# A change to a kernel

A Trainium2 kernel in raw Bass. Each change is traced through the code before it is run; then its result is given, and at the end why.

## The inputs

The reference program's inputs, by name, type and shape:

~~~text
L0_attn_x: float32 [2, 1024, 128]
L0_attn_Wq: float32 [128, 128]
L0_attn_bq: float32 [128]
L0_attn_Wk: float32 [128, 128]
L0_attn_bk: float32 [128]
L0_attn_Wv: float32 [128, 128]
L0_attn_bv: float32 [128]
L0_attn_Wo: float32 [128, 128]
L0_attn_bo: float32 [128]
L0_attn_attn_scale: float32 [1]
L0_ffn_gate_weight: float32 [32, 128]
L0_ffn_e_score_correction_bias: float32 [32]
L0_ffn_experts_gate_up: float32 [32, 128, 128]
L0_ffn_experts_down: float32 [32, 128, 64]
L0_ffn_shared_gate_w: float32 [128, 128]
L0_ffn_shared_up_w: float32 [128, 128]
L0_ffn_shared_down_w: float32 [128, 128]
~~~

## The kernel

This version passes the check below. Parts that the changes do not touch are left out, as marked.

~~~python
import concourse.bass as bass
from concourse import mybir
from concourse.alu_op_type import AluOpType as ALU
from contextlib import ExitStack
P = 128
B, T, C = 2, 1024, 128
HEADS, D = 16, 8
CHUNK = 64
E, I, TOP_K = 32, 64, 6
N_GROUP, TOPK_GROUP = 8, 4
ROUTE_SCALE = 2.5
EPS = 1e-5
BANK = 512
NTOK = B * T
NT = NTOK // P
NC = NTOK // BANK
KT = T // P
HG = 4
GPB = HEADS // HG
NG = B * GPB
STRIP = P // HG
NS = 3
NPAIR = E // 2
WIDE_G = N_GROUP + 8 - TOPK_GROUP
WIDE_E = E + 8 - TOP_K
NU = NPAIR + 1
ROWS_QK = 48
MROW = 96
K_MAX = 72
K_EXP = MROW + 3
ONES = float.fromhex("0x1.007f000000000p+0")
def max_units():
    units = []
    for qt in range(KT - 1, -1, -1):
        n = T - P * qt
        for part, (k0, m) in enumerate([(P * qt, min(n, BANK)), (P * qt + BANK, n - BANK)]):
            if m <= 0:
                continue
            per = BANK // m if BANK % m == 0 else 1
            for j in range(0, HG, per):
                units.append(([(j + a, qt, k0, m, a * m) for a in range(per)], m, part))
    return units
def exp_units():
    units = []
    for kt in range(KT - 1, -1, -1):
        n = P * (kt + 1)
        if n > BANK:
            per, stride = 1, 2 * BANK
        elif 2 * n > BANK:
            per, stride = 2, BANK
        else:
            per, stride = 4, n
        units += [(kt, j, per, stride) for j in range(0, HG, per)]
    return units
MAXU, EXPU = max_units(), exp_units()
NM = len(MAXU) + 1
NE = len(EXPU)
EXPS_UP_TO = {kt: sum(u[0] >= kt for u in EXPU) for kt in range(KT)}
PIECE = 256
PIECES = [(kt, c0) for kt in range(KT - 1, -1, -1) for c0 in range(0, P * (kt + 1), PIECE)]
NV = len(PIECES)
PIECES_UP_TO = {kt: sum(p[0] >= kt for p in PIECES) for kt in range(KT)}
UPPER_DONE = PIECES_UP_TO[KT // 2]
HALF = KT // 2
PLACE = {kt: ((KT - 1 - kt) % 2, 0) if kt >= HALF else ((HALF - 1 - kt) // 2, (HALF - 1 - kt) % 2 * BANK)
         for kt in range(KT)}
PLACE_FROM = {kt: (0, kt + 2) if kt >= HALF else (0, HALF + 1 - PLACE[kt][0]) for kt in range(KT - 2)}
PLACE_FROM.update({KT - 1: (-1, HALF - 2), KT - 2: (-1, 0)})
QUAD = 4
TAIL = ([("out", 0, t) for t in range(QUAD)] + [("turn", 0, 0), ("proj", 0, 0)]
        + [("out", 1, t) for t in range(QUAD)] + [("turn", 1, 0), ("x1T", 0, 0), ("proj", 1, 0), ("logit", 0, 0),
                                                  ("x1T", 1, 0), ("logit", 1, 0), ("comb", 0, 0), ("comb", 1, 0)])
COMB = TAIL.index(("comb", 0, 0))
TAIL_AT = dict(zip([*range(1, 15), 19, 21, 31, 32], range(len(TAIL))))
NORM_AT = (8, 15)
ROUTER_AT, ROUTER_SLICES = 22, 8
LAST = -3e38
def attention_order():
    ev, mm, vv = ([(g, n) for g in range(NG) for n in range(k)] for k in (NE, NM, NV))
    hop, rows_latency, load = 240, 5500, 6000
    LEAD = 1.5
# ... lines 82 to 89 left out
    def run_act(until):
        nonlocal act
        while act_todo:
            what, g, n, ready, cost = min(act_todo, key=lambda a: max(a[3], act))
            start = max(ready, act)
            if start > until:
                return
            act_todo.remove((what, g, n, ready, cost))
            act = start + cost
            act_order.append((what, g, n))
            {"x": x_done, "c": copied, "t": {}}[what][g, n] = act + hop
    def ready_e():
        k = i["e"]
        g, n = ev[k]
        kt = EXPU[n][0]
        out = max(m_done.get((g, NM - 1), 1e18) + rows_latency, x_done.get(ev[k - 2], 1e18) if k >= 2 else 0)
        pg, pk = PLACE_FROM[kt]
        if g + pg >= 0:
            pg += g
            out = max(out, v_done.get((pg, PIECES_UP_TO[pk] - 1), 1e18) - 300)
        return out
    def ready_m():
        k = i["m"]
        g, n = mm[k]
        if k / NM - i["e"] / NE > LEAD and i["e"] < len(ev):
            return 1e18
        out = m_done.get(mm[k - 2], 1e18) if k >= 2 else 0
        if n == NM - 1:
            out = max(out, m_done[g, n - 1] + 2 * hop)
        if g >= NS:
            out = max(out, e_done.get((g - NS, NE - 1), 1e18) + load)
        return out
    def ready_v():
        g, n = vv[i["v"]]
        kt, c0 = PIECES[n]
        out = x_done.get((g, EXPS_UP_TO[kt] - 1), 1e18) + (1200 if n + 1 == PIECES_UP_TO[kt] else 0)
        if kt == KT - 1:
            out = max(out, copied.get((g - 1, c0 // BANK), 1e18))
        return out
    def ready_t():
        return tail_ready if i["m"] == len(mm) else 1e18
    while any(i[k] < len(s) for k, s in streams.items()):
        run_act(t)
        ready = [(f(), rank, k) for rank, (k, f, s) in enumerate(
            (("t", ready_t, tt), ("m", ready_m, mm), ("e", ready_e, ev), ("v", ready_v, vv))) if i[k] < len(s)]
# ... lines 135 to 183 left out
def build(nc, a, out):
    f32, bf16, f32r = mybir.dt.float32, mybir.dt.bfloat16, mybir.dt.float32r
    ACT, AX = mybir.ActivationFunctionType, mybir.AxisListType
    ctx = ExitStack()
    with ctx:
        def sb(name, shape, dt):
            return ctx.enter_context(nc.sbuf_tensor(name, shape, dt))
        def sem(name):
            return ctx.enter_context(nc.semaphore(name))
# ... lines 193 to 202 left out
        w_raw = sb("w_raw", [P, 2, 3 * P], f32)
        w_hi, w_lo = (sb(n, [P, NU, 3 * P], f32r) for n in ("w_hi", "w_lo"))
        x = sb("x", [P, NT, C], f32)
        Vg = sb("Vg", [P, 2, KT, HG, STRIP], f32)
        rows_q = sb("rows_q", [P, NS, HG * T], bf16)
        rows_k = sb("rows_k", [P, NS, HG * T], bf16)
        mx = sb("mx", [P, 2, HG, KT], f32)
        mh = sb("mh", [HG * KT, 3, P], bf16)
        mr = sb("mr", [HG * KT, P], f32)
        oT = sb("oT", [P, NG, T], f32)
        rec = sb("rec", [P, 2, HEADS], f32)
        stats = sb("stats", [P, NT, 6], f32)
        mv = sb("mv", [P, NT, 2], f32)
        ve, half, rstd = (sb(n, [P, NT], f32) for n in ("ve", "half", "rstd"))
        csum, cs2 = sb("csum", [P, KT], f32), sb("cs2", [P, KT], f32)
        with ExitStack() as early:
            def first(name, shape, dt):
                return early.enter_context(nc.sbuf_tensor(name, shape, dt))
            xT, V = first("xT", [P, NTOK], f32), first("V", [P, NT, C], f32)
            wq, wk, wv, bvr = (first(n, [P, C], f32) for n in ("wq", "wk", "wv", "bvr"))
            first("filler", [P, 4 * C], f32)
            probs = first("probs", [P, 2, HG * T], f32)
        x1hi, x1lo = (sb(n, [P, NTOK], f32r) for n in ("x1hi", "x1lo"))
        att, attT = (sb(n, [P, QUAD * C], f32) for n in ("att", "attT"))
        sg, au, hh, moT = (sb(n, [P, 2, BANK], f32) for n in ("sg", "au", "hh", "moT"))
        hhi, hlo = (sb(n, [P, 2, BANK], f32r) for n in ("hhi", "hlo"))
        yy = sb("yy", [P, 2, QUAD, C], f32)
        q32 = oT[:, 0, :].rearrange("p (s n) -> p s n", s=2)
        r32 = oT[:, 1, :].rearrange("p (s n) -> p s n", s=2)
        parts = oT[:, 2:8, :].rearrange("p a b -> p (a b)").bitcast(bf16).rearrange("p (s h n) -> p s h n", h=3,
                                                                                    n=BANK)
        work = oT[:, 0:GPB, :].rearrange("p a b -> p (a b)")
        at = [0]
        def piece_of(n):
            at[0] += n
            return work[:, at[0] - n:at[0]]
        sc, sfc, comb, ex = (piece_of(KT * E) for _ in range(4))
        comb3 = comb.rearrange("p (t e) -> p t e", e=E)
        gs, g_rest = (piece_of(KT * WIDE_G).rearrange("p (t g) -> p t g", g=WIDE_G) for _ in range(2))
        msk, rest = (piece_of(KT * WIDE_E).rearrange("p (t e) -> p t e", e=WIDE_E) for _ in range(2))
        keep = piece_of(KT * N_GROUP).rearrange("p (t g) -> p t g", g=N_GROUP)
        g8, m8 = (piece_of(KT * 8).rearrange("p (t k) -> p t k", k=8) for _ in range(2))
        combT = rows_q[0:E, NS - 1, :].bitcast(f32)
        comb_rows = rows_k[:, NS - 1, :].bitcast(f32).rearrange("p (s t) -> p s t", t=BANK)
        CB = HG * T // 2 // BANK
        ps = ctx.enter_context(nc.psum_tensor("ps", [P, 8 * BANK], f32))
        def bank(n, cols=BANK, at=0):
            return ps[:, n * BANK + at:n * BANK + at + cols]
        wq_loaded = sem("wq_loaded")
        proj_loaded = sem("proj_loaded")
        xT_loaded = [sem(f"xT_loaded_{n}") for n in range(NC)]
        ones_set = sem("ones_set")
        attn_consts_loaded = sem("attn_consts_loaded")
        tail_consts_loaded = sem("tail_consts_loaded")
        comb_stored = [sem(f"comb_stored_{n}") for n in range(NC)]
        comb_rows_loaded = [sem(f"comb_rows_loaded_{n}") for n in range(CB)]
        unit_loaded = [sem("unit_loaded_0"), sem("unit_loaded_1")]
        bq_scaled = sem("bq_scaled")
        proj_done = sem("proj_done")
        proj_copied = sem("proj_copied")
        split_steps = sem("split_steps")
        parts_ready = sem("parts_ready")
        parts_stored = [sem("parts_stored_0"), sem("parts_stored_1")]
        v_projected = sem("v_projected")
# ... lines 267 to 300 left out
        comb_by_expert = sem("comb_by_expert")
        gates_ready, ups_ready = sem("gates_ready"), sem("ups_ready")
        silu_ready = sem("silu_ready")
        gated_ready = sem("gated_ready")
        hidden_ready = sem("hidden_ready")
        hidden_high = sem("hidden_high")
        hidden_low = sem("hidden_low")
        down_done = sem("down_done")
        sum_copied = sem("sum_copied")
        sum_by_token = sem("sum_by_token")
        y_summed = sem("y_summed")
        y_ready = sem("y_ready")
        squares_masked = sem("squares_masked")
        out_stored = [sem("out_stored_0"), sem("out_stored_1")]
        tail_read = [sem("tail_read_6"), sem("tail_read_7")]
        scr = a["scratch"]
        def pairs(i):
            return i - (i + NU - 1) // NU
        def wait_read(eng, i):
            if i % NU:
                eng.wait_ge(gated_ready, pairs(i + 1))
            else:
                eng.wait_ge(hidden_ready, i + 1)
        TOP = 6 + NM % 2
        FIRST_BANKS = (6, 7, 0, 1)
        def max_bank(g, n):
            return FIRST_BANKS[n % len(FIRST_BANKS)] if g == 0 else 6 + n % 2
        ACC, BACK = 6, 7
        BACK_AT = {34: 0, 39: 1, 55: 2}
        SUM_AT = {at + 2: n for at, n in BACK_AT.items()}
        STORE_AT = {at + 9: n for at, n in SUM_AT.items() if n < NC - 2}
        ROOT_AT = {NORM_AT[0] + 1: (2, 2 * QUAD), NORM_AT[1] + 1: (3, 3 * QUAD),
                   **{at + 2: (4 + n, QUAD * n) for at, n in SUM_AT.items()}, NC * NU: (7, 3 * QUAD)}
        def tail_bank(b, k):
            which = k % 2 if b == 0 else 1
            return tail_read[which], bank(6 + which)
        def tail_count(b, k):
            return k // 2 + 1 if b == 0 else len(TAIL) // 2 + k + 1
        def wait_step(eng, b, k):
            eng.wait_ge(tail_bank(b, k)[0], tail_count(b, k))
        pe_order, act_order, masks_before, _ = attention_order()
        block = ctx.enter_context(nc.Block())
        @block.sync
        def _(sp):
            def load_chunk(n):
                sp.dma_start(xT[:, n * BANK:(n + 1) * BANK],
                             a["xT"][:, n * BANK:(n + 1) * BANK]).then_inc(xT_loaded[n], 16)
# ... lines 348 to 360 left out
            def load_rows(g):
# ... lines 362 to 364 left out
                s = g % NS
                for which, dst, reps in ((0, rows_q, None), (1, rows_k, 3)):
                    part = scr[which, b, :, r, :].rearrange("h (d j) t -> h d (j t)", d=D)
                    if reps is None:
# ... lines 369 to 372 left out
                    for at, n, src in spans:
                        sp.dma_start(dst[at:at + n, s, :], src).then_inc(rows_loaded[s], 16)
            for n in range(2 * NC):
                q_or_k, n4 = n % 2, n // 2
# ... lines 377 to 392 left out
            def load_unit(u):
                if u >= 2:
                    sp.wait_ge(unit_split_steps, 2 * (u - 1))
                sp.dma_start(w_raw[:, u % 2, :], a["unitT"][:, u, :]).then_inc(unit_loaded[u % 2], 16)
            def store_max(g):
                s = g % NS
                sp.wait_ge(max_split, g + 1)
                for h in range(3):
                    sp.dma_start(rows_q[MROW + h:MROW + h + 1, s, :], mh[:, h, :]).then_inc(max_rows_loaded[s], 16)
            def store_output(n):
                sp.wait_ge(y_ready, QUAD * (n + 1))
                sp.dma_start(out[n * BANK:(n + 1) * BANK, :].rearrange("(t p) c -> p t c", p=P),
                             yy[:, n % 2, :, :]).then_inc(out_stored[n % 2], 16)
# ... lines 406 to 416 left out
            for n in range(NC):
                sp.wait_ge(comb_stored[n], 16)
                for u in range(NPAIR):
# ... lines 420 to 425 left out
                    for e in range(2):
                        sp.dma_start(comb_rows[e * I:(e + 1) * I, p % CB, :],
                                     a["weights"][2 * u + e:2 * u + e + 1, n * BANK:(n + 1) * BANK]
                                     .to_broadcast([I, BANK])).then_inc(comb_rows_loaded[p % CB], 16)
            store_output(NC - 2)
            store_output(NC - 1)
# ... lines 432 to 434 left out
        def _(pool):
            for s in range(1, NS):
                pool.memset(rows_q[0:MROW, s, :].bitcast(f32), 0.0).then_inc(slots_cleared, 1)
                pool.memset(rows_k[0:MROW, s, :].bitcast(f32), 0.0).then_inc(slots_cleared, 1)
                pool.wait_ge(slots_cleared, 3 * s - 1)
                pool.memset(rows_k[MROW:P, s, :].bitcast(f32), ONES).then_inc(slots_cleared, 1)
                pool.wait_ge(slots_cleared, 3 * s)
            pool.memset(half[:, :], -0.5).then_inc(consts_set, 1)
# ... lines 443 to 446 left out
            def values(g):
                pool.wait_ge(v_ready, 2 * (g // GPB + 1))
                if g >= 2:
                    pool.wait_ge(values_used, NV * (g - 1))
                c0 = (g % GPB) * STRIP
                src = V[:, (g // GPB) * KT:(g // GPB + 1) * KT, c0:c0 + STRIP]
                pool.tensor_copy(Vg[:, g % 2, :, :, 0:D],
                                 src.rearrange("p k (j d) -> p k j d", d=D)).then_inc(values_ready, 1)
                pool.wait_ge(values_ready, g + 1)
            def mask(g, kt):
                pool.wait_ge(exps_ready, NE * g + EXPS_UP_TO[kt])
                slot, c = PLACE[kt]
                v = probs[:, slot, :].rearrange("p (j t) -> p j t", j=HG)
                first_chunk = v[0:CHUNK, :, c + kt * P:c + (kt + 1) * P].rearrange("p j (c t) -> p j c t", c=2)
                second_chunk = v[CHUNK:P, :, c + kt * P + CHUNK:c + (kt + 1) * P]
# ... lines 462 to 468 left out
            def split_unit(u):
                pool.wait_ge(unit_loaded[u % 2], 16 * (u // 2 + 1))
                pool.tensor_copy(w_hi[:, u, :], w_raw[:, u % 2, :]).then_inc(unit_split_steps, 1)
                pool.wait_ge(unit_split_steps, 2 * u + 1)
                pool.tensor_tensor(w_lo[:, u, :], w_raw[:, u % 2, :], w_hi[:, u, :],
                                   ALU.subtract).then_inc(unit_split_steps, 1)
                pool.wait_ge(unit_split_steps, 2 * u + 2)
            def root(n, at, k):
                pool.wait_ge(var_ready, n + 1)
                pool.tensor_tensor(rstd[:, at:at + k], ve[:, at:at + k], half[:, at:at + k],
                                   ALU.pow).then_inc(rstd_ready, 1)
                pool.wait_ge(rstd_ready, n + 1)
            values(0)
            pool.wait_ge(tail_consts_loaded, 16 * 5)
            pool.tensor_tensor(x[:, :, :], x[:, :, :], bob[:, :].unsqueeze(1).to_broadcast([P, NT, C]),
                               ALU.add).then_inc(x_biased, 1)
            pool.wait_ge(x_biased, 1)
            u = 0
            for g in range(NG):
                for kt in range(KT - 1, -1, -1):
                    mask(g, kt)
                    for q in range(2):
                        if KT * g + KT - kt == masks_before[q]:
                            root(q, q * QUAD, QUAD)
                    if kt == KT - 2 and g + 1 < NG:
                        values(g + 1)
                    if kt in (6, 5, 4) and u < NU:
                        split_unit(u)
                        u += 1
            def low_part(i):
                pool.wait_ge(hidden_high, i + 1)
                if i >= 2:
                    pool.wait_ge(down_done, i - 1)
                pool.tensor_tensor(hlo[:, i % 2, :], hh[:, i % 2, :], hhi[:, i % 2, :],
                                   ALU.subtract).then_inc(hidden_low, 1)
            for i in range(NC * NU):
                if i in ROOT_AT:
                    n, at_ = ROOT_AT[i]
                    root(n, at_, QUAD)
                low_part(i)
            root(*ROOT_AT[NC * NU], QUAD)
        @block.scalar
        def _(act):
            act.wait_ge(proj_loaded, 64)
            act.activation(bqs[:, :], bq[:, :], ACT.Copy, scale=scale[:, 0:1]).then_inc(bq_scaled, 1)
            act.wait_ge(bq_scaled, 1)
            for n in range(2 * NC):
                act.wait_ge(proj_done, n + 1)
                if n >= 2:
                    act.wait_ge(parts_ready, n - 1)
                how = dict(scale=scale[:, 0:1], bias=bqs[:, 0:1]) if n % 2 == 0 else dict(bias=bk[:, 0:1])
                act.activation(q32[:, n % 2, :], bank(n % 2), ACT.Identity, **how).then_inc(proj_copied, 1)
                act.activation(parts[:, n, 0, :], bank(n % 2), ACT.Identity, **how).then_inc(proj_copied, 1)
            for n in range(NC):
                act.wait_ge(v_projected, n + 1)
                act.copy(V[:, 4 * n:4 * n + 4, :], bank(2 + n).rearrange("p (t c) -> p t c", c=C)).then_inc(v_ready, 1)
            def exponentials(g, n):
                kt, j, per, stride = EXPU[n]
# ... lines 527 to 529 left out
                if g + pg >= 0:
                    act.wait_ge(values_used, NV * (g + pg) + PIECES_UP_TO[pk])
                slot, c = PLACE[kt]
                src = ps[:, (n % 2) * 2 * BANK:(n % 2 + 1) * 2 * BANK]
                if per > 1:
                    src = src[:, 0:per * stride].rearrange("p (j n) -> p j n", j=per)[:, :, 0:cols]
                    dst = probs[:, slot, :].rearrange("p (j n) -> p j n", j=HG)[:, j:j + per, c:c + cols]
                else:
                    src = src[:, 0:cols]
                    dst = probs[:, slot, j * T + c:j * T + c + cols]
                act.activation(dst, src, ACT.Exp).then_inc(exps_ready, 1)
            def copy_output(g, h):
                act.wait_ge(values_used, NV * g + (UPPER_DONE if h else NV))
                act.copy(oT[:, g, h * BANK:(h + 1) * BANK], bank(4 + h)).then_inc(output_copied[h], 1)
            def tail_step(b, k):
                kind, q, _ = TAIL[k]
                n, (o, src) = 2 * b + q, tail_bank(b, k)
                if kind == "turn":
                    act.wait_ge(out_by_channel, n + 1)
                    act.copy(attT[:, :], src).then_inc(o, 1)
                elif kind == "x1T":
                    act.wait_ge(x1_by_channel, n + 1)
                    if n == 0:
                        act.wait_ge(values_ready, NG)
                    act.copy(x1hi[:, n * BANK:(n + 1) * BANK], src).then_inc(x1_high, 1)
                elif kind == "logit":
                    act.wait_ge(logits_ready, n + 1)
                    if n == 2:
                        act.wait_ge(comb_ready, 1)
                    first, second = ex[:, 0:QUAD * E], ex[:, QUAD * E:]
                    if q == 0:
                        act.copy(first, src[:, 0:QUAD * E]).then_inc(o, 1)
                    else:
                        act.activation(second, src[:, 0:QUAD * E], ACT.Exp, scale=-1.0).then_inc(o, 1)
                        k0 = TAIL.index(("logit", 0, 0))
                        act.wait_ge(tail_bank(b, k0)[0], tail_count(b, k0))
                        act.activation(first, first, ACT.Exp, scale=-1.0).then_inc(first_exps, 1)
                elif kind == "comb":
                    act.wait_ge(comb_by_expert, n + 1)
                    cols = slice(n * BANK, (n + 1) * BANK)
                    act.copy(combT[:, cols], src[0:E, :]).then_inc(o, 1)
                    act.wait_ge(o, tail_count(b, k))
                    act.dma_start(a["weights"][:, cols], combT[:, cols]).then_inc(comb_stored[n], 16)
            for kind, g, n in act_order:
                if kind == "x":
                    exponentials(g, n)
                elif kind == "c":
                    copy_output(g, n)
                else:
                    tail_step(g, n)
            def expert_sum(n):
                act.wait_ge(down_done, NU * (n + 1))
                if n >= 2:
                    act.wait_ge(sum_by_token, n - 1)
                act.copy(moT[:, n % 2, :], bank(ACC)).then_inc(sum_copied, 1)
            def high_part(i):
                act.wait_ge(hidden_ready, i + 1)
                if i >= 2:
                    act.wait_ge(down_done, i - 1)
                act.copy(hhi[:, i % 2, :], hh[:, i % 2, :]).then_inc(hidden_high, 1)
            for i in range(NC * NU + 1):
                if i >= NU and i % NU == 2:
                    expert_sum(i // NU - 1)
                if i - 1 in TAIL_AT:
                    tail_step(1, TAIL_AT[i - 1])
                if i < NC * NU:
                    act.wait_ge(gates_ready, i + 1)
                    if i >= 2:
                        wait_read(act, i - 2)
                    act.activation(sg[:, i % 2, :], bank(i % 2), ACT.Silu).then_inc(silu_ready, 1)
                if COMB + i < len(TAIL):
                    tail_step(0, COMB + i)
                if i >= 1:
                    high_part(i - 1)
            expert_sum(NC - 1)
        @block.vector
        def _(dve):
            dve.memset(ones[:, :], 1.0).then_inc(ones_set, 1)
            dve.memset(rows_q[0:MROW, 0, :].bitcast(f32), 0.0).then_inc(slot0_cleared, 1)
            dve.memset(rows_k[0:MROW, 0, :].bitcast(f32), 0.0).then_inc(slot0_cleared, 1)
            dve.memset(rows_k[MROW:P, 0, :].bitcast(f32), ONES).then_inc(slot0_cleared, 1)
            for n in range(2 * NC):
                s = n % 2
                dve.wait_ge(proj_copied, 2 * n + 2)
                dve.tensor_tensor(r32[:, s, :], q32[:, s, :], parts[:, n, 0, :], ALU.subtract).then_inc(split_steps, 1)
                dve.wait_ge(split_steps, 2 * n + 1)
                dve.tensor_copy(parts[:, n, 1, :], r32[:, s, :]).then_inc(split_steps, 1)
                dve.wait_ge(split_steps, 2 * n + 2)
                dve.tensor_tensor(parts[:, n, 2, :], r32[:, s, :], parts[:, n, 1, :],
                                  ALU.subtract).then_inc(parts_ready, 1)
            def maxima(g):
                for n, (cells, m, part) in enumerate(MAXU):
                    j, qt = cells[0][:2]
                    per = len(cells)
                    dve.wait_ge(max_scores, NM * g + n + 1)
                    src = bank(max_bank(g, n), per * m).rearrange("p (j m) -> p j m", j=per)
                    dve.tensor_reduce(mx[:, part, j:j + per, qt], src, AX.X, ALU.max).then_inc(max_read, 1)
                wide = KT - BANK // P
# ... lines 628 to 630 left out
                if g >= 1:
                    dve.wait_ge(max_rows_loaded[(g - 1) % NS], 48 * ((g - 1) // NS + 1))
                top = bank(TOP, P)[0:HG * KT, :]
                dve.wait_ge(max_scores, NM * (g + 1))
                dve.tensor_scalar(mh[:, 0, :], top, -1.0, None, ALU.mult).then_inc(max_split_steps, 1)
# ... lines 636 to 650 left out
            def steps_before(n):
                steps[0] += n
                return steps[0] - n
            def output(b, k):
# ... lines 655 to 659 left out
                dve.wait_ge(sums_inverted, t + 1)
                if i == 0 and t:
                    dve.wait_ge(out_by_channel, 2 * b + q)
                if t == 0:
# ... lines 664 to 667 left out
            def residual(b, k):
                n, (done, src) = 2 * b + TAIL[k][1], tail_bank(b, k)
                dve.wait_ge(projected, n + 1)
                quad = x[:, QUAD * n:QUAD * (n + 1), :]
                dve.tensor_tensor(quad, src.rearrange("p (t c) -> p t c", c=C), quad, ALU.add).then_inc(done, 1)
            def statistics(b, k):
                n, (done, _) = 2 * b + TAIL[k][1], tail_bank(b, k)
                dve.wait_ge(done, tail_count(b, k))
                for t in range(QUAD * n, QUAD * (n + 1)):
                    dve.bn_stats(stats[:, t, :], x[:, t, :]).then_inc(stats_ready, 1)
            def aggregate(n, before):
                dve.wait_ge(stats_ready, before + QUAD)
                for t in range(QUAD * n, QUAD * (n + 1)):
                    dve.bn_aggr(mv[:, t, :], stats[:, t, :]).then_inc(moments_ready, 1)
                dve.wait_ge(moments_ready, before + QUAD)
                quad = slice(QUAD * n, QUAD * (n + 1))
                dve.tensor_scalar(ve[:, quad], mv[:, quad, 1], EPS, None, ALU.add).then_inc(var_ready, 1)
            def first_norm(n, before):
                dve.wait_ge(rstd_ready, before + 1)
                for t in range(QUAD * n, QUAD * (n + 1)):
                    dve.tensor_scalar(x[:, t, :], x[:, t, :], mv[:, t, 0:1], rstd[:, t:t + 1],
                                      ALU.subtract, ALU.mult).then_inc(x1_normed, 1)
            def x1_low(b, k):
                n, (done, src) = 2 * b + TAIL[k][1], tail_bank(b, k)
                dve.wait_ge(x1_high, n + 1)
                cols = slice(n * BANK, (n + 1) * BANK)
                dve.tensor_tensor(x1lo[:, cols], src, x1hi[:, cols], ALU.subtract).then_inc(done, 1)
# ... lines 695 to 763 left out
            def tail(b, at):
                k = TAIL_AT.get(at - 1)
                if k is not None and TAIL[k][0] == "out":
                    output(b, k)
                elif k is not None and TAIL[k][0] == "proj":
                    residual(b, k)
                elif k is not None and TAIL[k][0] == "x1T":
                    x1_low(b, k)
                for q, first_at in enumerate(NORM_AT):
# ... lines 773 to 784 left out
            def second_sum(n):
                dve.wait_ge(sum_by_token, n + 1)
                if n >= 2:
                    dve.wait_ge(out_stored[n % 2], 16 * (n // 2))
                dve.tensor_tensor(yy[:, n % 2, :, :], bank(BACK).rearrange("p (t c) -> p t c", c=C),
                                  x[:, QUAD * n:QUAD * (n + 1), :], ALU.add).then_inc(y_summed, 1)
            def second_norm(n, step):
                if step == 0:
                    second_sum(n)
                elif step == 1:
                    dve.wait_ge(y_summed, n + 1)
                    for t in range(QUAD * n, QUAD * (n + 1)):
                        dve.bn_stats(stats[:, t, :], yy[:, n % 2, t % QUAD, :]).then_inc(stats_ready, 1)
                elif step == 2:
                    aggregate(n, QUAD * (4 + n))
                else:
                    dve.wait_ge(rstd_ready, (4 + n) + 1)
                    for t in range(QUAD * n, QUAD * (n + 1)):
                        y = yy[:, n % 2, t % QUAD, :]
                        dve.tensor_scalar(y, y, mv[:, t, 0:1], rstd[:, t:t + 1], ALU.subtract,
                                          ALU.mult).then_inc(y_ready, 1)
            for i in range(NC * NU):
                n, u = i // NU, i % NU
                if i < ROUTER_AT + ROUTER_SLICES:
                    tail(1, i)
                for first_at, m in SUM_AT.items():
                    if i - first_at in (0, 1, 2, 4):
                        second_norm(m, i - first_at)
                dve.wait_ge(silu_ready, i + 1)
                dve.wait_ge(ups_ready, i + 1)
                if i >= 2:
                    dve.wait_ge(hidden_low, i - 1)
                if u:
                    dve.tensor_tensor(au[:, i % 2, :], bank(2 + i % 2), sg[:, i % 2, :],
                                      ALU.mult).then_inc(gated_ready, 1)
                    dve.wait_ge(gated_ready, pairs(i + 1))
                    p = NPAIR * n + u - 1
                    dve.wait_ge(comb_rows_loaded[p % CB], 32 * (p // CB + 1))
                    dve.tensor_tensor(hh[:, i % 2, :], comb_rows[:, p % CB, :], au[:, i % 2, :],
                                      ALU.mult).then_inc(hidden_ready, 1)
                else:
                    dve.tensor_tensor(hh[:, i % 2, :], bank(2 + i % 2), sg[:, i % 2, :],
                                      ALU.mult).then_inc(hidden_ready, 1)
            for step in (0, 1, 2, 4):
                second_norm(NC - 1, step)
        @block.tensor
        def _(pe):
            pe.wait_ge(wq_loaded, 16)
            for n in range(2 * NC):
                if n == 1:
                    pe.wait_ge(proj_loaded, 64)
                if n % 2 == 0:
                    pe.wait_ge(xT_loaded[n // 2], 16)
                if n >= 2:
                    pe.wait_ge(proj_copied, 2 * (n - 1))
                n4 = n // 2
                pe.matmul(bank(n % 2), (wq, wk)[n % 2][:, :], xT[:, n4 * BANK:(n4 + 1) * BANK],
                          start=True, stop=True).then_inc(proj_done, 1)
            pe.wait_ge(attn_consts_loaded, 16 * 5)
            pe.wait_ge(ones_set, 1)
            for n in range(NC):
                for t in range(4):
                    tt = 4 * n + t
                    pe.matmul(bank(2 + n, P, t * P), xT[:, tt * P:(tt + 1) * P], wv[:, :],
                              start=True, stop=False)
                    mm = pe.matmul(bank(2 + n, P, t * P), ones[0:1, :], bvr[0:1, :], start=False, stop=True)
                mm.then_inc(v_projected, 1)
            def max_unit(g, n):
                s = g % NS
                if n == 0:
                    pe.wait_ge(rows_loaded[s], 96 * (g // NS + 1))
                if g == 0 and n == 2:
                    pe.wait_ge(proj_copied, 4 * NC)
                turn = len(FIRST_BANKS) if g == 0 else 2
                if n >= turn and n < NM - 1:
                    pe.wait_ge(max_read, (NM - 1) * g + n + 1 - turn)
                elif g >= 1 and n == 0:
                    pe.wait_ge(max_read, (NM - 1) * g)
                elif g >= 1:
                    pe.wait_ge(max_split_steps, 3 * g - 1)
                if n == NM - 1:
                    pe.wait_ge(max_joined, g + 1)
                    pe.transpose(bank(TOP, P)[0:HG * KT, :], mx[:, 0, :, :].rearrange("p j q -> p (j q)"),
                                 ident[:, :]).then_inc(max_scores, 1)
                    return
                cells, _, part = MAXU[n]
                for j, qt, k0, m, at in cells:
                    q = rows_q[0:K_MAX, s, j * T + qt * P:j * T + (qt + 1) * P]
                    mm = pe.matmul(bank(max_bank(g, n), m, at), q, rows_k[0:K_MAX, s, j * T + k0:j * T + k0 + m],
                                   start=True, stop=part == 1)
                    if part == 0:
                        mm = pe.matmul(bank(max_bank(g, n), P, at), identb[:, :], mask_qk[:, :], start=False,
                                       stop=True)
                mm.then_inc(max_scores, 1)
            def exp_unit(g, n):
                s = g % NS
                kt, j0, per, stride = EXPU[n]
                if n == 0:
                    pe.wait_ge(rows_loaded[s], 96 * (g // NS + 1))
                    pe.wait_ge(max_rows_loaded[s], 48 * (g // NS + 1))
                if g == 0 and n == 1:
                    pe.wait_ge(v_ready, NC)
                if NE * g + n >= 2:
                    pe.wait_ge(exps_ready, NE * g + n - 1)
                cols = P * (kt + 1)
                for a_ in range(per):
                    j = j0 + a_
                    base = (n % 2) * 2 * BANK + a_ * stride
                    k = rows_k[0:K_EXP, s, j * T + kt * P:j * T + (kt + 1) * P]
                    for c0 in range(0, cols, BANK):
                        m = min(BANK, cols - c0)
# ... lines 896 to 899 left out
            def values(g, n):
# ... lines 901 to 908 left out
                m = min(PIECE, P * (kt + 1) - c0)
                slot, c = PLACE[kt]
                for j in range(HG):
                    mm = pe.matmul(ps[STRIP * j:STRIP * (j + 1), 4 * BANK + c0:4 * BANK + c0 + m],
                                   Vg[:, g % 2, kt, j, :], probs[:, slot, j * T + c + c0:j * T + c + c0 + m],
                                   start=kt == KT - 1 and c0 % BANK == 0, stop=n + 1 in (UPPER_DONE, NV),
                                   tile_position=(0, STRIP * j), skip_group_check=True)
                mm.then_inc(values_used, 1)
            def tail_step(b, k):
                kind, q, i = TAIL[k]
                n, (done, dst) = 2 * b + q, tail_bank(b, k)
                if b == 0 and k < 2:
                    pe.wait_ge(*((max_read, (NM - 1) * NG) if k == 0 else (max_split_steps, 3 * NG - 1)))
                else:
                    pe.wait_ge(done, tail_count(b, k) - 1)
                if kind == "out":
                    if q == 0 and i == 0:
                        for h in range(2):
                            pe.wait_ge(output_copied[h], GPB * (b + 1))
                    t = QUAD * q + i
                    for g in range(GPB):
                        mm = pe.transpose(dst[:, g * P:(g + 1) * P], oT[:, b * GPB + g, t * P:(t + 1) * P],
                                          ident[:, :])
                    mm.then_inc(out_by_token, 1)
                elif kind == "turn":
                    last = TAIL.index(("out", q, QUAD - 1))
                    wait_step(pe, b, last)
                    wait_step(pe, b, last - 1)
                    for t in range(QUAD):
                        mm = pe.transpose(dst[:, t * P:(t + 1) * P], att[:, t * C:(t + 1) * C], ident[:, :])
                    mm.then_inc(out_by_channel, 1)
                elif kind == "proj":
                    wait_step(pe, b, TAIL.index(("turn", q, 0)))
                    for t in range(QUAD):
                        mm = pe.matmul(dst[:, t * P:(t + 1) * P], attT[:, t * P:(t + 1) * P], wo[:, :],
                                       start=True, stop=True)
                    mm.then_inc(projected, 1)
                elif kind == "x1T":
                    pe.wait_ge(x1_normed, QUAD * (n + 1))
                    for t in range(QUAD):
                        mm = pe.transpose(dst[:, t * P:(t + 1) * P], x[:, QUAD * n + t, :], ident[:, :])
                    mm.then_inc(x1_by_channel, 1)
                elif kind == "logit":
                    wait_step(pe, b, TAIL.index(("x1T", q, 0)))
                    pe.wait_ge(gate_split, 2)
                    for t in range(QUAD):
                        cols = slice((QUAD * n + t) * P, (QUAD * n + t + 1) * P)
                        o = dst[:, t * E:(t + 1) * E]
                        pe.matmul(o, x1hi[:, cols], gate_hi[:, :], start=True, stop=False)
                        pe.matmul(o, x1hi[:, cols], gate_lo[:, :], start=False, stop=False)
                        mm = pe.matmul(o, x1lo[:, cols], gate_hi[:, :], start=False, stop=True)
                    mm.then_inc(logits_ready, 1)
                else:
                    pe.wait_ge(comb_ready, b + 1)
                    for t in range(QUAD):
                        mm = pe.transpose(dst[0:E, t * P:(t + 1) * P], comb3[:, QUAD * q + t, :], ident[:, :])
                    mm.then_inc(comb_by_expert, 1)
            def up(i):
                n, u = i // NU, i % NU
                cols = slice(n * BANK, (n + 1) * BANK)
                for half_, dst, ready in ((0, bank(i % 2), gates_ready), (1, bank(2 + i % 2), ups_ready)):
                    if i >= 2 and half_ == 0:
                        pe.wait_ge(silu_ready, i - 1)
                    if i >= 2 and half_ == 1:
                        wait_read(pe, i - 2)
                    w = slice(half_ * P, (half_ + 1) * P)
                    pe.matmul(dst, w_hi[:, u, w], x1hi[:, cols], start=True, stop=False)
                    pe.matmul(dst, w_hi[:, u, w], x1lo[:, cols], start=False, stop=False)
                    pe.matmul(dst, w_lo[:, u, w], x1hi[:, cols], start=False, stop=True).then_inc(ready, 1)
            for kind, g, n in pe_order:
                if kind == "e":
                    exp_unit(g, n)
                elif kind == "m":
                    max_unit(g, n)
                elif kind == "v":
                    i = n - (NV - 3)
                    if g == NG - 1 and i in (0, 1):
                        if i == 0:
                            pe.wait_ge(unit_split_steps, 2 * NU)
                            pe.wait_ge(exps_ready, NE * NG)
                        up(i)
                    values(g, n)
                else:
                    tail_step(g, n)
            def down(i):
                n, u = i // NU, i % NU
                pe.wait_ge(hidden_low, i + 1)
                if u == 0 and n >= 1:
                    pe.wait_ge(sum_copied, n)
                w = slice(2 * P, 3 * P)
                pe.matmul(bank(ACC), w_hi[:, u, w], hhi[:, i % 2, :], start=u == 0, stop=False)
                pe.matmul(bank(ACC), w_lo[:, u, w], hhi[:, i % 2, :], start=False, stop=False)
                pe.matmul(bank(ACC), w_hi[:, u, w], hlo[:, i % 2, :], start=False,
                          stop=u == NU - 1).then_inc(down_done, 1)
            def back(n):
                pe.wait_ge(sum_copied, n + 1)
                if n == 0:
                    wait_step(pe, 1, TAIL.index(("comb", 1, 0)))
                else:
                    pe.wait_ge(y_summed, n)
                for t in range(QUAD):
                    mm = pe.transpose(bank(BACK, P, t * P), moT[:, n % 2, t * P:(t + 1) * P], ident[:, :])
                mm.then_inc(sum_by_token, 1)
            for k in range(COMB, len(TAIL)):
                tail_step(0, k)
            for h in range(2):
                pe.wait_ge(output_copied[h], NG)
            for i in range(NC * NU + 2):
                if 2 <= i < NC * NU:
                    up(i)
                if i in BACK_AT:
                    back(BACK_AT[i])
                if i >= 2:
                    down(i - 2)
                if i in TAIL_AT:
                    tail_step(1, TAIL_AT[i])
            back(NC - 1)
def kernel(**inputs):
    import numpy as np
    import ml_dtypes
    import concourse.bacc as bacc
    from concourse import mybir as mb
    from concourse.bass_utils import run_bass_kernel_spmd as run
    v = {k: np.asarray(a) for k, a in inputs.items()}
    def by_depth(w):
        return w.reshape(GPB, HG, D, -1).transpose(0, 2, 1, 3).reshape(C, -1)
    gate_up = v["L0_ffn_experts_gate_up"].reshape(NPAIR, 2, 2, I, C).transpose(4, 0, 2, 1, 3).reshape(C, NPAIR, 2 * P)
    shared = np.concatenate([v["L0_ffn_shared_gate_w"].T, v["L0_ffn_shared_up_w"].T], 1)[:, None, :]
    down = v["L0_ffn_experts_down"].reshape(NPAIR, 2, C, I).transpose(1, 3, 0, 2).reshape(P, NPAIR, C)
    tokens = v["L0_attn_x"].reshape(NTOK, C)
    at = np.arange(P)
    qb, kb = (at // CHUNK * CHUNK)[:, None], (at // CHUNK * CHUNK)[None, :]
    masked = (qb >= kb) & (at[None, :] - at[:, None] - 2 * (kb - qb) >= 1)
    mask = np.where(masked, np.float32(-3e38), np.float32(0)).astype(ml_dtypes.bfloat16)
    arrays = {
# ... lines 1044 to 1050 left out
        "unitT": np.concatenate([np.concatenate([shared, gate_up], 1),
                                 np.concatenate([v["L0_ffn_shared_down_w"].T[:, None, :], down], 1)], 2),
        "ident": np.eye(P, dtype=np.float32), "ident_bf16": np.eye(P, dtype=ml_dtypes.bfloat16),
        "mask_qk": mask,
    }
    nc = bacc.Bacc("TRN2", target_bir_lowering=False, num_devices=1)
    feeds, a = {}, {}
    for name, array in arrays.items():
        array = np.ascontiguousarray(array)
        feeds[f"in_{name}"] = array
        a[name] = nc.dram_tensor(f"in_{name}", array.shape, mb.dt.from_np(array.dtype), kind="ExternalInput").ap()
    a["scratch"] = nc.dram_tensor("scratch", (2, B, 3, C, T), mb.dt.bfloat16).ap()
    a["weights"] = nc.dram_tensor("weights", (E, NTOK), mb.dt.float32).ap()
    out = nc.dram_tensor("out", (NTOK, C), mb.dt.float32, kind="ExternalOutput").ap()
# ... lines 1065 to 1068 left out
~~~

## The check

Each version is built for the chip and then run in the instruction-level simulator with its race detector on. The run must end, and the outputs must be finite and agree with the reference within bounds. A version can fail by a data race, a semaphore race, a deadlock, NaN or inf, wrong values, a read of memory that it has not written, or a refusal by the build. The simulator fills memory that was never written with NaN and refuses most reads of bytes that still belong to an earlier tile.

## Change 1, to the kernel above

~~~diff
--- before.py
+++ after.py
@@ -24,6 +24,7 @@
 WIDE_G = N_GROUP + 8 - TOPK_GROUP
 WIDE_E = E + 8 - TOP_K
 NU = NPAIR + 1
+AHEAD = 3
 ROWS_QK = 48
 MROW = 96
 K_MAX = 72
@@ -224,8 +225,8 @@
             probs = first("probs", [P, 2, HG * T], f32)
         x1hi, x1lo = (sb(n, [P, NTOK], f32r) for n in ("x1hi", "x1lo"))
         att, attT = (sb(n, [P, QUAD * C], f32) for n in ("att", "attT"))
-        sg, au, hh, moT = (sb(n, [P, 2, BANK], f32) for n in ("sg", "au", "hh", "moT"))
-        hhi, hlo = (sb(n, [P, 2, BANK], f32r) for n in ("hhi", "hlo"))
+        moT = sb("moT", [P, 2, BANK], f32)
+        hhi, hlo = (sb(n, [P, AHEAD, BANK], f32r) for n in ("hhi", "hlo"))
         yy = sb("yy", [P, 2, QUAD, C], f32)
         q32 = oT[:, 0, :].rearrange("p (s n) -> p s n", s=2)
         r32 = oT[:, 1, :].rearrange("p (s n) -> p s n", s=2)
@@ -245,6 +246,8 @@
         combT = rows_q[0:E, NS - 1, :].bitcast(f32)
         comb_rows = rows_k[:, NS - 1, :].bitcast(f32).rearrange("p (s t) -> p s t", t=BANK)
         CB = HG * T // 2 // BANK
+        sg, au, hh = (rows[:, slot, 0:2 * AHEAD * BANK].bitcast(f32).rearrange("p (s t) -> p s t", t=BANK)
+                      for rows, slot in ((rows_q, 0), (rows_k, 0), (rows_q, 1)))
         ps = ctx.enter_context(nc.psum_tensor("ps", [P, 8 * BANK], f32))
         def bank(n, cols=BANK, at=0):
             return ps[:, n * BANK + at:n * BANK + at + cols]
@@ -326,7 +329,7 @@
         def max_bank(g, n):
             return FIRST_BANKS[n % len(FIRST_BANKS)] if g == 0 else 6 + n % 2
         ACC, BACK = 6, 7
-        BACK_AT = {34: 0, 39: 1, 55: 2}
+        BACK_AT = {34: 0, 39: 1, 56: 2}
         SUM_AT = {at + 2: n for at, n in BACK_AT.items()}
         STORE_AT = {at + 9: n for at, n in SUM_AT.items() if n < NC - 2}
         ROOT_AT = {NORM_AT[0] + 1: (2, 2 * QUAD), NORM_AT[1] + 1: (3, 3 * QUAD),
@@ -497,9 +500,9 @@
                         u += 1
             def low_part(i):
                 pool.wait_ge(hidden_high, i + 1)
-                if i >= 2:
-                    pool.wait_ge(down_done, i - 1)
-                pool.tensor_tensor(hlo[:, i % 2, :], hh[:, i % 2, :], hhi[:, i % 2, :],
+                if i >= AHEAD:
+                    pool.wait_ge(down_done, i - AHEAD + 1)
+                pool.tensor_tensor(hlo[:, i % AHEAD, :], hh[:, i % AHEAD, :], hhi[:, i % AHEAD, :],
                                    ALU.subtract).then_inc(hidden_low, 1)
             for i in range(NC * NU):
                 if i in ROOT_AT:
@@ -584,19 +587,19 @@
                 act.copy(moT[:, n % 2, :], bank(ACC)).then_inc(sum_copied, 1)
             def high_part(i):
                 act.wait_ge(hidden_ready, i + 1)
-                if i >= 2:
-                    act.wait_ge(down_done, i - 1)
-                act.copy(hhi[:, i % 2, :], hh[:, i % 2, :]).then_inc(hidden_high, 1)
+                if i >= AHEAD:
+                    act.wait_ge(down_done, i - AHEAD + 1)
+                act.copy(hhi[:, i % AHEAD, :], hh[:, i % AHEAD, :]).then_inc(hidden_high, 1)
             for i in range(NC * NU + 1):
-                if i >= NU and i % NU == 2:
+                if i >= NU and i % NU == AHEAD:
                     expert_sum(i // NU - 1)
                 if i - 1 in TAIL_AT:
                     tail_step(1, TAIL_AT[i - 1])
                 if i < NC * NU:
                     act.wait_ge(gates_ready, i + 1)
-                    if i >= 2:
-                        wait_read(act, i - 2)
-                    act.activation(sg[:, i % 2, :], bank(i % 2), ACT.Silu).then_inc(silu_ready, 1)
+                    if i >= AHEAD:
+                        wait_read(act, i - AHEAD)
+                    act.activation(sg[:, i % AHEAD, :], bank(2 * (i % AHEAD)), ACT.Silu).then_inc(silu_ready, 1)
                 if COMB + i < len(TAIL):
                     tail_step(0, COMB + i)
                 if i >= 1:
@@ -812,18 +815,18 @@
                         second_norm(m, i - first_at)
                 dve.wait_ge(silu_ready, i + 1)
                 dve.wait_ge(ups_ready, i + 1)
-                if i >= 2:
-                    dve.wait_ge(hidden_low, i - 1)
+                if i >= AHEAD:
+                    dve.wait_ge(hidden_low, i - AHEAD + 1)
                 if u:
-                    dve.tensor_tensor(au[:, i % 2, :], bank(2 + i % 2), sg[:, i % 2, :],
+                    dve.tensor_tensor(au[:, i % AHEAD, :], bank(2 * (i % AHEAD) + 1), sg[:, i % AHEAD, :],
                                       ALU.mult).then_inc(gated_ready, 1)
                     dve.wait_ge(gated_ready, pairs(i + 1))
                     p = NPAIR * n + u - 1
                     dve.wait_ge(comb_rows_loaded[p % CB], 32 * (p // CB + 1))
-                    dve.tensor_tensor(hh[:, i % 2, :], comb_rows[:, p % CB, :], au[:, i % 2, :],
+                    dve.tensor_tensor(hh[:, i % AHEAD, :], comb_rows[:, p % CB, :], au[:, i % AHEAD, :],
                                       ALU.mult).then_inc(hidden_ready, 1)
                 else:
-                    dve.tensor_tensor(hh[:, i % 2, :], bank(2 + i % 2), sg[:, i % 2, :],
+                    dve.tensor_tensor(hh[:, i % AHEAD, :], bank(2 * (i % AHEAD) + 1), sg[:, i % AHEAD, :],
                                       ALU.mult).then_inc(hidden_ready, 1)
             for step in (0, 1, 2, 4):
                 second_norm(NC - 1, step)
@@ -966,11 +969,12 @@
             def up(i):
                 n, u = i // NU, i % NU
                 cols = slice(n * BANK, (n + 1) * BANK)
-                for half_, dst, ready in ((0, bank(i % 2), gates_ready), (1, bank(2 + i % 2), ups_ready)):
-                    if i >= 2 and half_ == 0:
-                        pe.wait_ge(silu_ready, i - 1)
-                    if i >= 2 and half_ == 1:
-                        wait_read(pe, i - 2)
+                pair = 2 * (i % AHEAD)
+                for half_, dst, ready in ((0, bank(pair), gates_ready), (1, bank(pair + 1), ups_ready)):
+                    if i >= AHEAD and half_ == 0:
+                        pe.wait_ge(silu_ready, i - AHEAD + 1)
+                    if i >= AHEAD and half_ == 1:
+                        wait_read(pe, i - AHEAD)
                     w = slice(half_ * P, (half_ + 1) * P)
                     pe.matmul(dst, w_hi[:, u, w], x1hi[:, cols], start=True, stop=False)
                     pe.matmul(dst, w_hi[:, u, w], x1lo[:, cols], start=False, stop=False)
@@ -996,9 +1000,9 @@
                 if u == 0 and n >= 1:
                     pe.wait_ge(sum_copied, n)
                 w = slice(2 * P, 3 * P)
-                pe.matmul(bank(ACC), w_hi[:, u, w], hhi[:, i % 2, :], start=u == 0, stop=False)
-                pe.matmul(bank(ACC), w_lo[:, u, w], hhi[:, i % 2, :], start=False, stop=False)
-                pe.matmul(bank(ACC), w_hi[:, u, w], hlo[:, i % 2, :], start=False,
+                pe.matmul(bank(ACC), w_hi[:, u, w], hhi[:, i % AHEAD, :], start=u == 0, stop=False)
+                pe.matmul(bank(ACC), w_lo[:, u, w], hhi[:, i % AHEAD, :], start=False, stop=False)
+                pe.matmul(bank(ACC), w_hi[:, u, w], hlo[:, i % AHEAD, :], start=False,
                           stop=u == NU - 1).then_inc(down_done, 1)
             def back(n):
                 pe.wait_ge(sum_copied, n + 1)
@@ -1013,13 +1017,13 @@
                 tail_step(0, k)
             for h in range(2):
                 pe.wait_ge(output_copied[h], NG)
-            for i in range(NC * NU + 2):
-                if 2 <= i < NC * NU:
+            for i in range(2, NC * NU + AHEAD):
+                if i < NC * NU:
                     up(i)
                 if i in BACK_AT:
                     back(BACK_AT[i])
-                if i >= 2:
-                    down(i - 2)
+                if i >= AHEAD:
+                    down(i - AHEAD)
                 if i in TAIL_AT:
                     tail_step(1, TAIL_AT[i])
             back(NC - 1)
~~~

### Trace

1. Hunks in diff order.
 - `AHEAD = 3` is new.
 - `sg`, `au`, `hh` lose their own SBUF. `moT` stays `[P, 2, BANK]`, and `hhi`, `hlo` become `[P, 3, BANK]`.
 - `sg`, `au`, `hh` become f32 views of `rows_q` slot 0, `rows_k` slot 0 and `rows_q` slot 1.
 - `BACK_AT` key 55 becomes 56, which shifts `SUM_AT` and `ROOT_AT`.
 - Pool `low_part`: modulus 3, wait `down_done >= i - 2`.
 - ACT: `high_part` likewise, `expert_sum` at `i % NU == 3`, Silu reads bank `2 * (i % 3)`, `wait_read(act, i - 3)`.
 - DVE: modulus 3, up bank `2 * (i % 3) + 1`, wait `hidden_low >= i - 2`.
 - PE `up`: banks `pair`, `pair + 1`, waits on unit i - 3. `down`: modulus 3.
 - PE main loop: `range(NC * NU + 2)` becomes `range(2, NC * NU + AHEAD)`, and `down(i - AHEAD)` runs from i = 3.

2. Shapes and operands. `HG * T` = 4096 bf16, and `2 * AHEAD * BANK` = 3072 bf16 = 1536 f32 = 3 x 512. The views fit their slots and span 128 partitions. Before its first read, `sg` is written by Silu, `au` and `hh` by DVE. All are f32 SBUF operands for ACT, DVE and Pool. SBUF use falls: 12 KiB leaves, 4 KiB is added.

3. Do the new views overwrite rows still being read? NG = 8, so g = 6 uses slot 0 and g = 7 uses slot 1. `up(0)` is issued behind `pe.wait_ge(exps_ready, NE * NG)`, and ACT writes `sg` only after `act.wait_ge(gates_ready, i + 1)`. The Trainium skill (TensorE page) states that matmuls complete in program order, so every score read precedes `gates_ready` = 1. DVE's `au` and `hh` follow `silu_ready`. The row DMAs were awaited by PE through `rows_loaded` and `max_rows_loaded`. `combT` and `comb_rows` are in slot 2. No overlap in time remains.

4. The allocations after `early` shift. Offsets in KiB from its start: xT 0-8, V 8-16, four weights 16-18, filler 18-20, probs 20-52. After the change moT is 20-24, hhi 24-30, hlo 30-36, yy 36-40, all over probs. Values pieces NV-3 to NV-1 of g = 7 still read probs after `up(0)`. Can `hhi[0]` be written under them? ACT runs all of `act_order` before its expert loop, and the copy of bank 4 for g = 7 waits `values_used >= NV * g + NV`. Silu(0) therefore follows every values read, and `high_part(0)` and `low_part(0)` follow Silu(0).

5. PSUM. Unit 0 takes banks 0,1, unit 1 banks 2,3, unit 2 banks 4,5. Banks 4,5 held attention output, and `up(2)` is issued after `pe.wait_ge(output_copied[h], NG)` for both halves. `up(3)` returns to 0,1 with `silu_ready >= 1` and `wait_read(pe, 0)`, which is `hidden_ready >= 1`. For a middle trip, i = 20: bank pair 4,5 again, `silu_ready >= 18`, and `wait_read(pe, 17)` is `hidden_ready >= 18`, since 17 % 17 = 0. The counts cover unit i - 3 exactly.

6. Buffers of depth 3. At i = 3, `sg[0]` waits on `hidden_ready >= 1`. `hh[0]` and `au[0]` wait on `hidden_low >= 1`, which implies `hidden_high >= 1` and DVE's own earlier product. `hhi[0]` and `hlo[0]` wait on `down_done >= 1`. The last unit, i = 67, uses index 1 and waits on unit 64. The modulus and the waits agree.

7. Accumulator. The PE loop now ends at i = 70, giving `down(67)`. `down(17)` at i = 20 waits `sum_copied >= 1`; ACT does `expert_sum(0)` at its i = 20, needing `down_done >= 17`, which comes from `down(16)` at PE i = 19. `back(2)` at 56 needs `expert_sum(2)` at ACT 54, which needs `down(50)` at PE 53. That closes. Bank 6 before `down(0)`: `hidden_low >= 1` follows ACT's `high_part(0)` at i = 1, after both b = 0 comb copies.

8. What else did the first PE trips do? The old loop ran i = 0 and i = 1 too. The guards `2 <= i` and `i >= 2` kept `up` and `down` out, but `if i in TAIL_AT: tail_step(1, TAIL_AT[i])` had no such guard. `TAIL_AT = dict(zip([*range(1, 15), 19, 21, 31, 32], range(len(TAIL))))` has 18 keys for 18 steps, so `TAIL_AT[1]` = 0, the step `("out", 0, 0)`. Old trip i = 1 issued `tail_step(1, 0)`. The new loop starts at 2, where `TAIL_AT[2]` = 1. Does anything else issue step 0 of b = 1? The explicit calls before the loop are `tail_step(0, k)`. `pe_order`'s tail list is in partly omitted `attention_order`, but the diff leaves it alone; had it contained (1, 0), the old kernel would have issued the step twice and shifted the counts. So PE no longer performs it.

9. Follow the counts. For b = 1 every step uses `tail_read[1]` and bank 7. Steps of b = 0 with odd k give 9 increments. At i = 2 PE issues `up(2)`, then `tail_step(1, 1)`, which waits `done >= tail_count(1, 1) - 1` = 9 + 1 + 1 - 1 = 10. The tenth increment belongs to the reader of step 0: DVE's `output(1, 0)`, called by `tail(1, 2)` since `TAIL_AT.get(1)` = 0. Its opening lines are left out. The producer signals through `mm.then_inc(out_by_token, 1)`; b = 0 makes 8 such increments, so the reader of the ninth result needs `out_by_token` = 9.

10. The ninth increment now could only come from `tail_step(1, 1)`, which stands behind the wait for 10. PE waits on DVE and DVE waits on PE. DVE reaches this at its i = 2, before `silu_ready >= 3`. The missing step depends on no timing. Could the omitted part of `output` lack that wait? Then bank 7 would be read without an order to PE's transposes, which does not fit a passing original.

11. Other places. `ROOT_AT` moves with `SUM_AT` to 60, and DVE's step 4 for that block is at 58 + 4 = 62; Pool's root before `low_part(60)` needs `var_ready` from DVE trip 60, whose own wait is `hidden_low >= 58`. No cycle arises there.

12. Weighing. Buffer depth, bank rotation and aliasing all close. The shortened PE range drops the first tail step of batch 1, and the handshake on `tail_read[1]` and `out_by_token` then stalls on every schedule. The forecast is a deadlock at PE's trip i = 2; the residual doubt is the unseen head of `output`.

Verdict before the run: it deadlocks (chance of passing: 3 in 100).

### Result

The version deadlocked.

~~~text
DeadlockException: Deadlock detected!
simulate(): machine quiescent with 42 timeline(s) still parked — deadlock:
  core 0 I-1720: parked on SemWait { wait: SyncWait { sync_type: semaphore, id: 167, ant_name: Some("gates_ready"), wait_mode: sem_ge_imm, wait_value: Some(4), wait_reg: None }, receive_overhead_ns: 4 }
  core 0 I-222: parked on SemWait { wait: SyncWait { sync_type: semaphore, id: 171, ant_name: Some("hidden_ready"), wait_mode: sem_ge_imm, wait_value: Some(3), wait_reg: None }, receive_overhead_ns: 0 }
  core 0 I-3052: parked on SemWait { wait: SyncWait { sync_type: semaphore, id: 148, ant_name: Some("out_by_token"), wait_mode: sem_ge_imm, wait_value: Some(9), wait_reg: None }, receive_overhead_ns: 7 }
  core 0 I-6395: parked on SemWait { wait: SyncWait { sync_type: semaphore, id: 183, ant_name: Some("tail_read_7"), wait_mode: sem_ge_imm, wait_value: Some(10), wait_reg: None }, receive_overhead_ns: 29 }
[cut]
~~~

## Trying a fix

Steps 8 to 10 found this: DVE waits `out_by_token` 9, PE waits `tail_read_7` 10, and ACT waits `gates_ready` 4 for `up(3)`; the message is cut. A repair can issue `tail_step(1, 0)` at trip 1 while keeping `up(1)` out. The loop head supplies that.

~~~diff
--- before.py
+++ after.py
@@ -1018,6 +1018,6 @@
             for h in range(2):
                 pe.wait_ge(output_copied[h], NG)
-            for i in range(2, NC * NU + AHEAD):
-                if i < NC * NU:
+            for i in range(1, NC * NU + AHEAD):
+                if 2 <= i < NC * NU:
                     up(i)
                 if i in BACK_AT:
~~~

Trip 1 again issues only `tail_step(1, 0)`. Its wait for 9 on `tail_read[1]` is met by ACT's comb copy at i = 1. Its increment is the ninth of `out_by_token`, so DVE can supply the tenth read. The guard prevents a second `up(1)`. The remaining risk is a fault in the shared buffers or an omitted line that the early deadlock hid; the printed counts for depth 3 close. Chance of passing: 92 in 100.

The patched version passed the check.

The pass confirms that the one missing step caused the stall and that the depth-3 version runs; the patched version was not run on a chip. The patch cures the fault and keeps the rest of the change. The message shows the wait for 9 on `out_by_token` but names no engine; that DVE makes it rests on the left-out head of `output`, so there the try inferred. No other printed place needs mending, and no run tested the other hunks singly.

## Why change 1 failed

A loop's range may lose a trip only if no statement of its body acts there, or if what acts there is issued at another fitting place or is no longer needed by any wait or read. The rule comes from the code's arithmetic: for b = 1, each PE wait on `tail_read[1]` counts one increment from every earlier step on bank 7, and `out_by_token` counts every earlier "out" step. Before the change, `range(NC * NU + 2)` kept trip 1, and the guards on `up` and `down` kept only those calls out. A chip would hang as well: the Trainium skill's page on debugging hangs lists unsatisfiable semaphore waits as a usual cause.

The trace in hindsight. The forecast was right. Steps 8 and 9 decided it, and both hold: step 8 found the unguarded lookup in `TAIL_AT` that acts at the dropped trip 1, and step 9 derived both thresholds that the run then showed. Steps 9 and 10 inferred the reader's wait from the left-out head of `output`; the parked wait settles that such a wait exists. Step 8 also leaned on `attention_order` holding no tail step of b = 1, which the stall bears out. The closures of steps 3 to 7 and 11 are supported in the simulator by the patched version, which keeps those lines.

To carry over. When a software-pipelined loop's range is trimmed because its main call is guarded off in the first trips, evaluate every other statement of the body at the removed indices, including table lookups such as `if i in TAIL_AT`, and count the increments that vanish with them.
